# A change to a kernel

A Trainium2 kernel in raw Bass. Each change is traced through the code before it is run; then its result is given, and at the end why.

## The inputs

From the reference program:

~~~python
kernel_name = 'mk_seq_postln_d1_jaxref_r4_8f460c'
~~~

The reference program's inputs, by name, type and shape:

~~~text
L0_attn_x: float32 [1, 4096, 256]
L0_attn_Wd_q_w: float32 [256, 128]
L0_attn_Wd_q_b: float32 [128]
L0_attn_Wu_q_w: float32 [128, 256]
L0_attn_Wu_q_b: float32 [256]
L0_attn_Wq_r_w: float32 [128, 256]
L0_attn_Wq_r_b: float32 [256]
L0_attn_Wk_r_w: float32 [256, 256]
L0_attn_Wk_r_b: float32 [256]
L0_attn_Wd_kv_w: float32 [256, 128]
L0_attn_Wd_kv_b: float32 [128]
L0_attn_Wu_k_w: float32 [128, 256]
L0_attn_Wu_k_b: float32 [256]
L0_attn_Wu_v_w: float32 [128, 256]
L0_attn_Wu_v_b: float32 [256]
L0_attn_Wo_w: float32 [256, 256]
L0_attn_Wo_b: float32 [256]
L0_ffn_weight_int8: int8 [256, 256]
L0_ffn_weight_scale: float32 [256, 1]
L0_ffn_bias: float32 [256]
~~~

## The kernel

This version passes the check below. Parts that the changes do not touch are left out, as marked.

~~~python
import numpy as np
import concourse.bass as bass
from concourse import mybir
from contextlib import ExitStack
S = 4096
D = 256
DQ = 128
H = 16
HD = D // H
EPS = 1e-5
SCALE = 1.0 / float(np.sqrt(np.float32(H + DQ + DQ)))
CH = 512
NCH = S // CH
HALF = S // 2
TH = HALF // 128
NT = 2 * H
PAIRS = NT // 2
KT = S // 128
QB = HALF // CH
BATCHES1 = ((TH, 22), (22, 28), (28, KT))
BATCHES2 = ((0, 12), (12, 22), (22, KT))
UPPER = KT // 2
BY_VECTOR = (15, 30, 31)
ORDER = [(kt, j) for n in range(14) for j in range(QB) for kt in (n, UPPER + n)] + [(14, j) for j in range(QB)]
assert len(ORDER) == (KT - len(BY_VECTOR)) * QB
SLOT_BANKS = ((0, 4), (4, 2))
D_BANK, OT = 6, 7
UNIT_BLOCKS = sum(n for _, n in SLOT_BANKS)
UNITS = 4
RING = UNITS * UNIT_BLOCKS
def make_groups():
    groups = []
    for par in range(2):
        left = list(ORDER)
        while left:
            n = SLOT_BANKS[len(groups) % 2][1]
            groups.append((par, left[:n]))
            left = left[n:]
    return groups
GROUPS = make_groups()
NG = len(GROUPS)
CYCLES = 2 * len(BY_VECTOR)
STEPS_A_CYCLE = NG // CYCLES
assert NG % 2 == 0 and NG == CYCLES * STEPS_A_CYCLE
BLOCK_STEPS = (0, 3, 6, 9)
AHEAD = 2
def group_place(g):
    return g // 2 % UNITS * UNIT_BLOCKS + g % 2 * SLOT_BANKS[0][1]
PLACE = {(par, kt, j): group_place(g) + n for g, (par, blocks) in enumerate(GROUPS) for n, (kt, j) in enumerate(blocks)}
def make_values():
    ready = []
    for g, (par, blocks) in enumerate(GROUPS):
        ready += [(g, par, kt) for kt, j in blocks if [b for b in ORDER if b[0] == kt][-1] == (kt, j)]
    for c in range(CYCLES):
        ready.append((STEPS_A_CYCLE * c + 6, c // len(BY_VECTOR), BY_VECTOR[c % len(BY_VECTOR)]))
    at = [[] for _ in range(NG)]
    earliest = 3
    for par in range(2):
        step = earliest
        for g, _, kt in sorted(r for r in ready if r[1] == par):
            step = max(step, g)
            at[min(step, NG - 1)].append((par, kt))
            step += 1
        earliest = step + 2
    return at
VALUES = make_values()
VALUE_ORDER = [v for at in VALUES for v in at]
assert [par for par, _ in VALUE_ORDER] == [0] * KT + [1] * KT
def value_count(par, kt):
    return VALUE_ORDER.index((par, kt)) + 1
def group_needs(g):
    mine = {group_place(g) + n for n in range(len(GROUPS[g][1]))}
    need = None
    for back in range(1, 2 * NG):
        pair, other = divmod(g - back, NG)
        par, blocks = GROUPS[other]
        for n, (kt, _) in enumerate(blocks):
            if group_place(other) + n in mine:
                mine.discard(group_place(other) + n)
                count = 2 * KT * pair + value_count(par, kt)
                need = count if need is None else max(need, count)
        if not mine:
            return need
    raise AssertionError
HK = 3 * HD
PROJECT_PAIR = 9
STATS_PAIR = 10
NORM_PAIR = 11
KR = 6 * HD
KM = KR + 3
K_SCALE = 2.0 ** 6
Q_SCALE = float(np.float32(SCALE / np.log(2.0) * 2.0 ** 8))
UNIT = 2.0 ** 14
EXP_SCALE = float(np.float32(np.log(2.0) / UNIT))
SHIFT_K = -(2.0 ** 7)
LOWEST = -126.0 * UNIT
TO_BITS = 2.0 ** 23 / UNIT
LEAD = 0.013534166053898067
POLY = [float(np.float32(c / LEAD)) for c in
        (0.50996422, 0.31201605, 0.16661336, -0.0021252)]
V_SCALE = float(np.float32(LEAD / 2))
THETA = (np.float32(10000.0) ** (np.float32(-2.0) * np.arange(D // 2, dtype=np.float32))
         / np.float32(D // 2)).astype(np.float32)
TURNED = 32
assert not THETA[TURNED // 2:].any()
FRACTION = 0.55
SUM_LOW = 2.0 ** -88
SUM_HIGH = 2.0 ** 90
SHIFT_MOST = 126.0 / (1.0 - FRACTION) * FRACTION * UNIT / -SHIFT_K
SQUARE_MOST = 6.0e4 ** 2
MAGIC = 1.5 * 2.0 ** 23
W_DQ, W_DKV, W_KR, W_UK, W_QR, W_UQ, W_UV, W_O, W_END = np.cumsum(
    [0, 2 * DQ, 2 * DQ, 2 * D, D, D, D, D, 2 * D]).tolist()
B_DQ, B_DKV, B_KR, B_UK, B_QR, B_UQ, B_UV, B_END = 0, 1, 2, 4, 6, 8, 10, 12
def build(nc, xT_d, x_d, w_d, bias_d, rows_d, tab_d, sel_d, ident_d, w8_d, out_d,
          sum_low=SUM_LOW):
    fp32 = mybir.dt.float32
    fp16 = mybir.dt.float16
    bf16 = mybir.dt.bfloat16
    int32 = mybir.dt.int32
    ALU = mybir.AluOpType
    ACT = mybir.ActivationFunctionType
    AX = mybir.AxisListType.X
    ds = bass.ds
    ctx = ExitStack()
    with ctx:
        def sb(name, shape, dt):
            return ctx.enter_context(nc.sbuf_tensor(name, shape, dt))
        def sem(name):
            return ctx.enter_context(nc.semaphore(name))
        def dram(name, shape, dt):
            return nc.dram_tensor(name, shape, dt).ap()
        q_dram = dram("q_halves", [2, 2, D, HALF], fp16)
        k_dram = dram("k_halves", [2, D, S], fp16)
        q32_dram = dram("q_whole", [2, D, HALF], fp32)
        k32_dram = dram("k_whole", [D, S], fp32)
        m_dram = dram("row_shift", [2, H, HALF], fp16)
        v_dram = dram("head_values", [H, 128, KT * HD], fp32)
        o_dram = dram("head_out", [2, D, HALF], fp32)
        q_rows = q_dram.rearrange("a s (h r) c -> a (s h) r c", r=HD)
        k_rows = k_dram.rearrange("a (h r) c -> a h r c", r=HD)
        m_rows = m_dram.rearrange("s h c -> (s h) c")
        o_rows = o_dram.rearrange("s (h r) c -> (s h) r c", r=HD)
        q3_dram = dram("q_thirds", [3, 2, D, HALF], bf16)
        k3_dram = dram("k_thirds", [3, D, S], bf16)
        m3_dram = dram("row_shift_thirds", [3, 2, H, HALF], bf16)
        q3_rows = q3_dram.rearrange("a s (h r) c -> a (s h) r c", r=HD)
        k3_rows = k3_dram.rearrange("a (h r) c -> a h r c", r=HD)
        m3_rows = m3_dram.rearrange("a s h c -> a (s h) c")
        w = sb("w", [128, W_END], fp32)
        bias = sb("bias", [128, B_END], fp32)
        bias1 = sb("bias1", [128, 2], fp32)
        rows = sb("rows", [128, 4, D], fp32)
        bo, fb = (rows[:, n, :] for n in range(2))
        fs2 = rows[:, 2:4, :]
        sel32 = sb("sel32", [128, 2, H], fp32)
        sel = sb("sel", [128, 2, H], bf16)
        ident = sb("ident", [128, 128], fp32)
        identb = sb("identb", [128, 128], bf16)
        zero_row = sb("zero_row", [1, CH], bf16)
        ones = sb("ones", [128, 128], fp32)
        bv_wide = sb("bv_wide", [128, 2, 128], fp32)
        w8 = sb("w8", [128, 2, D], int32)
        wscaled = w[:, 0:2 * D].rearrange("p (c n) -> p c n", c=2)
        wparts = [w[:, (2 + n) * D:(3 + n) * D].bitcast(bf16).rearrange("p (c n) -> p c n", c=2) for n in range(3)]
        assert 5 * D <= W_UV
        ctkv = sb("ctkv", [128, S], fp32)
        Kst = [sb(f"Kst{p}", [128, HALF], fp16) for p in range(2)]
        Qst = [sb(f"Qst{p}", [128, HALF], fp16) for p in range(2)]
        Vh = [sb(f"Vh{p}", [128, KT, 2 * HD], fp32) for p in range(2)]
        pool_a = sb("parts_or_sums", [128, 4 * 3 * CH], fp32)
        parts = {n: [pool_a[:, (2 * m + p) * 2 * CH:(2 * m + p + 1) * 2 * CH].bitcast(fp16)
                     .rearrange("p (a k c) -> p a k c", a=2, k=2) for p in range(2)] for m, n in enumerate("kq")}
        shift = pool_a[0:H, 8 * CH:8 * CH + HALF].bitcast(fp16)
        o_raw, turned, row_inv = (pool_a[:, n * CH:(n + 1) * CH] for n in range(3))
        o_norm = [pool_a[:, (3 + p) * CH:(4 + p) * CH] for p in range(2)]
        few = CH // 32
        sum_inv = sb("sum_inv", [128, few], fp32)
        sums_ok = sb("sums_ok", [128, few], fp32)
        range_ok = sb("range_ok", [H, 4], fp32)
        small = sb("small", [128, 10], fp32)
        absmax = sb("absmax", [128, 4], fp32)
        xs = sb("xs", [128, 2], fp32)
        flag = sb("flag", [1, 1], int32)
        kmax = sb("kmax", [H, 6], fp32)
        gmax = sb("gmax", [128, H], fp32)
        grest = sb("grest", [H, 128], fp32)
        gpart = sb("gpart", [H, 3, 128], bf16)
        bn = sb("bn", [128, 32, 6], fp32)
        mv = sb("mv", [128, 32, 2], fp32)
        rstd = sb("rstd", [128, 32], fp32)
        nmr = sb("nmr", [128, 32], fp32)
        arena = sb("arena", [128, 30 * 1024], fp32)
        def cut(at, shape, dt=fp32):
            n = int(np.prod(shape)) // (2 if dt in (bf16, fp16) else 1)
            a = arena[:, at:at + n]
            if dt != fp32:
                a = a.bitcast(dt)
            if len(shape) == 2:
                a = a.rearrange("p (a b) -> p a b", b=shape[1])
            return a
        K1 = 1024
        C = {n: [cut((2 * m + p) * K1, (2, CH)) for p in range(2)] for m, n in enumerate("kq")}
        A = {n: [cut(4 * K1 + (2 * m + p) * CH, (CH,)) for p in range(2)] for m, n in enumerate("kq")}
        B = {n: [cut(6 * K1 + (2 * m + p) * CH, (CH,))[0:TURNED, :] for p in range(2)] for m, n in enumerate("kq")}
        tab = [cut((8 + p) * K1, (2, CH))[0:TURNED, :, :] for p in range(2)]
        xT = [cut((10 + p) * K1, (2, CH)) for p in range(2)]
        ctq = [cut(12 * K1 + p * CH, (CH,)) for p in range(2)]
        sq = {n: cut((13 + 4 * m) * K1, (2, S), bf16) for m, n in enumerate("kq")}
        shift_row = cut(21 * K1, (HALF,), fp16)[0:1, :]
        V = arena[:, 22 * K1:30 * K1].rearrange("p (h t r) -> p h t r", h=H, r=HD)
        P = arena[:, 0:RING * CH]
        bits = arena[:, 12 * K1:14 * K1]
        mantissa = arena[:, 14 * K1:16 * K1]
        power = arena[:, 16 * K1:18 * K1]
        poly = [arena[:, (18 + 2 * p) * K1:(20 + 2 * p) * K1] for p in range(2)]
        Y = cut(22 * K1, (KT, D))
        qf = arena[:, 8 * K1:16 * K1]
        qi = arena[:, 16 * K1:20 * K1].bitcast(bf16).rearrange("p (t n) -> p t n", n=D)
        qT = arena[:, 0:4 * K1].bitcast(bf16).rearrange("p (k s) -> p k s", k=2)
        Z = [ctkv[:, :].rearrange("p (t n) -> p t n", n=D), cut(4 * K1, (TH, D))]
        K3 = cut(0, (S,), bf16)
        Q3 = cut(2 * K1, (HALF,), bf16)
        P3 = arena[:, 3 * K1:5 * K1]
        whole = cut(5 * K1, (2, CH))
        rest = cut(6 * K1, (2, CH))
        thirds = [cut(7 * K1 + n * CH, (2, CH), bf16) for n in range(3)]
        def heads_out(half, k, at, n, rows=slice(0, 128)):
            if half == 0:
                return ctkv[rows, k * HALF + at:k * HALF + at + n]
            return (bits, mantissa)[k][rows, at:at + n]
        PS = ctx.enter_context(nc.psum_tensor("PS", [128, 8 * CH], fp32))
        def bank(b, n=1):
            return PS[:, b * CH:(b + n) * CH]
        s_w = sem("first_weights_in")
        s_w2 = sem("other_weights_in")
        s_c = sem("constants_in")
        s_x = [sem(f"x_chunk_in{p}") for p in range(2)]
        s_tab = [sem(f"tables_in{p}") for p in range(2)]
        s_mm = sem("projected")
        s_ev = sem("evacuated")
        s_swap = {n: [sem(f"{n}_swapped{p}") for p in range(2)] for n in "kq"}
        s_rope = sem("rope_products")
        s_dve = sem("vector_step")
        s_parts = {n: [sem(f"{n}_parts_out{p}") for p in range(2)] for n in "kq"}
        s_const = sem("constants_made")
        s_row = sem("shift_row_made")
        s_rows_in = sem("shift_rows_in")
        s_scaled = sem("biases_scaled")
        s_bias = sem("biases_added")
        s_len = sem("squared_lengths")
        s_shift = sem("shifts_made")
        s_m = sem("shifts_out")
        s_vout = sem("values_out")
        s_v0 = sem("first_values")
        s_bo = sem("value_bias_projected")
        s_bo2 = sem("out_bias_made")
        s_wp = sem("ffn_weight_part_step")
        s_range = sem("range_step")
        s_sums = sem("sums_begun")
        s_ones = sem("ones_made")
        s_bad = sem("bad_sum_step")
        s_count = sem("bad_counted")
        s_flag = sem("flag_known")
        t_in = sem("t_whole_in")
        t_step = sem("t_third_step")
        t_out = sem("t_thirds_out")
        t_rows = sem("t_minus_one_rows")
        g_in = sem("g_stack_in")
        g_s = sem("g_scores")
        g_red = sem("g_reduced")
        g_tr = sem("g_transposed")
        g_m = sem("g_shift_step")
        g_out = sem("g_shift_out")
        e_fin = sem("first_tiles_normed_by_scalar")
        e_zv = sem("last_tiles_normed_by_vector")
        e_am = sem("row_abs_max")
        e_zb = sem("second_half_plus_bias")
        e_t1 = sem("abs_max_row")
        e_sc = sem("x_scale_step")
        e_t2 = sem("x_scale_spread")
        e_qf = sem("rounded_step")
        e_qp = sem("rounded_step_pool")
        e_qi = sem("integers")
        e_tr = sem("integers_transposed")
        e_qt = sem("transposed_out")
        e_ff = sem("ffn_product")
        e_y2 = sem("ffn_added")
        e_bn2 = sem("tile_stats2")
        e_mv2 = sem("tile_moments2")
        e_sd2 = sem("deviations2")
        e_rs2 = sem("inverse_deviations2")
        e_fa = sem("out_by_scalar")
        e_fv = sem("out_by_vector")
        e_out = sem("stored")
        class Attention:
            def __init__(self, tag):
                self.stack = [sem(f"{tag}stack_in{p}") for p in range(2)]
                self.vh = [sem(f"{tag}head_values_in{p}") for p in range(2)]
                self.qk = sem(f"{tag}scores")
                self.exp = sem(f"{tag}exps")
                self.pv = sem(f"{tag}value_products")
                self.norm = sem(f"{tag}normalised_step")
                self.out = [sem(f"{tag}head_out{p}") for p in range(2)]
                self.last = sem(f"{tag}last_heads_in")
                self.heads = [sem(f"{tag}heads_in{p}") for p in range(2)]
                self.y = sem(f"{tag}x_in")
                self.yb = sem(f"{tag}x_plus_bias")
                self.proj = sem(f"{tag}out_projected")
                self.added = sem(f"{tag}residual_added")
                self.bn = sem(f"{tag}tile_stats")
# ... lines 312 to 314 left out
                self.z = sem(f"{tag}tiles_normed")
                self.zb = sem(f"{tag}normed_plus_bias")
                self.am = sem(f"{tag}quarter_abs_max")
        fast, full = Attention("a_"), Attention("f_")
# ... lines 319 to 324 left out
        NSTEP = 7
        EV0, ST0, RP0 = 8, 16, 12
        GRP = 8
        STEPS = 8
        ROPE = 6
        E0 = EV0 + GRP * NCH
        VALUE_BANKS = [4, 5, 6, 7, 4, 5, 6, 7, 0, 1, 2, 3, 4, 5, 6, 7]
        PER_PAIR = CYCLES * QB
        def load_stack(sp, s, t, par):
            h = t % H
            for half in range(2):
                low = 64 * half
                for at, first, n in ((0, 0, 2), (2, 0, 1)):
                    sp.dma_start(Kst[par][low + HD * at:low + HD * (at + n), :],
                                 k_rows[first:first + n, ds(h, 1), :, half * HALF:(half + 1) * HALF]
                                 .rearrange("a h r c -> (a h) r c")).then_inc(s, 16)
                for at, first, n in ((0, 0, 1), (1, 0, 2)):
                    sp.dma_start(Qst[par][low + HD * at:low + HD * (at + n), :],
                                 q_rows[first:first + n, ds(t, 1), :, :]
                                 .rearrange("a h r c -> (a h) r c")).then_inc(s, 16)
        def load_shift(sp, s, t, par):
            for half in range(2):
                sp.dma_start(Qst[par][64 * half + HK:64 * half + HK + 1, :], m_rows[ds(t, 1), :]).then_inc(s, 16)
        STACK_INC = 10 * 16
        def load_values(sp, s, t, par):
            sp.dma_start(Vh[par][:, :, 0:HD],
                         v_dram[ds(t % H, 1), :, :].rearrange("a p (t r) -> (a p) t r", r=HD)).then_inc(s, 16)
        def load_thirds(sp, s, t):
            h = t % H
            def head_rows(src, at, first, n, copies):
                part = src[first:first + n, ds(at, 1), :, :].rearrange("a h r c -> (a h) r c")
                return part if n == copies else part.broadcast_to([copies, HD, part.shape[2]])
            first = 0
            for n in (3, 2, 1):
                sp.dma_start(K3[HD * first:HD * (first + n), :], head_rows(k3_rows, h, 0, n, n)).then_inc(s, 16)
                sp.dma_start(Q3[HD * first:HD * (first + n), :], head_rows(q3_rows, t, 3 - n, 1, n)).then_inc(s, 16)
                first += n
        def store_head(sp, a, t, count, par):
            sp.wait_ge(a.norm, NORM0 + NSTEP * count + 5)
            for j in range(QB):
                sp.dma_start(o_rows[ds(t, 1), :, j * CH:(j + 1) * CH].rearrange("a r c -> (a r) c"),
                             o_norm[par][32 * j:32 * j + HD, :]).then_inc(a.out[par], 16)
        def attention_sync(sp, a, first, end):
            with sp.Fori(first, end) as i:
                for par in range(2):
                    sp.wait_ge(a.qk, QK0 + NG * i + NG // 2 * (par + 1))
                    load_stack(sp, a.stack[par], 2 * i + 2 + par, par)
                    load_shift(sp, a.stack[par], 2 * i + 2 + par, par)
                    store_head(sp, a, 2 * i + par, 2 * i + par, par)
                    load_values(sp, a.vh[par], 2 * i + 2 + par, par)
        def load_heads(sp, a, half, parts):
            for par in range(2):
                sp.wait_ge(a.out[par], 1 + 16 * QB * (PAIRS // 2 if half == 0 else PAIRS - 1))
            for k, rows in parts:
                sp.dma_start(heads_out(half, k, 0, HALF, rows),
                             o_dram[half, k * 128 + rows.start:k * 128 + rows.stop, :]).then_inc(a.heads[half], 16)
        EVERY, MOST = slice(0, 128), slice(0, 128 - 2 * HD)
        def last_heads(sp, a):
            for par in range(2):
                first = 128 - (2 - par) * HD
                sp.wait_ge(a.norm, NORM0 + NSTEP * (NT - 2 + par) + 5)
                for j in range(QB):
                    sp.dma_start(heads_out(1, 1, j * CH, CH, slice(first, first + HD)),
                                 o_norm[par][32 * j:32 * j + HD, :]).then_inc(a.last, 16)
        def attention_tensor(pe, a):
            def score_block(out, par, kt, j):
                low = 64 * (kt // UPPER)
                at = kt % UPPER * 128
                return nc.tensor.matmul(out, Kst[par][low:low + HK + 1, at:at + 128],
                                        Qst[par][low:low + HK + 1, j * CH:(j + 1) * CH], start=True, stop=True)
            def scores(g):
                par, blocks = GROUPS[g]
                for k, (kt, j) in enumerate(blocks):
                    last = score_block(bank(SLOT_BANKS[g % 2][0] + k), par, kt, j)
                last.then_inc(a.qk, 1)
            def block(n, par, kt, j):
                pe.wait_ge(b_bits, n)
                score_block(bank(D_BANK), par, kt, j).then_inc(b_qk, 1)
            def cycle_block(i, c, j):
                after, of = divmod(c + AHEAD, CYCLES)
                par = of // len(BY_VECTOR)
                if of % len(BY_VECTOR) == 0 and j == 0:
                    pe.wait_ge(a.stack[par], STACK_INC * (i + after + 1))
                block(PER_PAIR * i + QB * (c + AHEAD) + j, par, BY_VECTOR[of % len(BY_VECTOR)], j)
# ... lines 409 to 423 left out
            def project_step(n):
                pe.wait_ge(b_bits, PER_PAIR * PROJECT_PAIR + QB * AHEAD + 3 * n + 1)
                for k in range(2):
                    last = project_tile(2 * n + k, PS[:, D_BANK * CH + k * D:D_BANK * CH + (k + 1) * D])
                last.then_inc(a.proj, 1)
# ... lines 429 to 466 left out
        def bias_out():
            for k in range(2):
                last = nc.tensor.matmul(PS[:, OT * CH:OT * CH + D], bv_wide[:, k, :],
                                        w[:, W_O + k * D:W_O + (k + 1) * D], start=k == 0, stop=k == 1)
            last.then_inc(s_bo, 1)
        def project_tile(t, out, cs=(0, 1), starts=True, stops=True):
            for c in cs:
                last = nc.tensor.matmul(out, heads_out(t // TH, c, t % TH * 128, 128),
                                        w[:, W_O + c * D:W_O + (c + 1) * D], start=c == 0 and starts, stop=c == 1 and stops)
            return last
        PROJECT = (5, 6, 7)
        def project_half(pe, a, half):
            pe.wait_ge(a.heads[half], 16 * 2)
            for g in range(TH // 2):
                n = TH // 2 * half + g
                if g >= len(PROJECT):
                    pe.wait_ge(a.added, n - len(PROJECT) + 1)
                for k in range(2):
                    at = PROJECT[g % len(PROJECT)] * CH + k * D
                    last = project_tile(2 * n + k, PS[:, at:at + D])
                last.then_inc(a.proj, 1)
            pe.wait_ge(a.added, TH // 2 * (half + 1))
# ... lines 489 to 506 left out
        def serial_attention_scalar(act, a):
            with act.Fori(0, NT) as t:
                for kt in range(KT):
                    act.wait_ge(a.qk, QK0 + KT * t + kt + 1)
                    act.wait_ge(a.pv, PV0 + KT * t + kt)
                    nc.scalar.activation(P3, bank(0, QB), ACT.Exp, scale=EXP_SCALE,
                                         bias=small[:, 8 + (kt in BY_VECTOR):9 + (kt in BY_VECTOR)]).then_inc(a.exp, 1)
        def serial_attention_vector(dve, a):
            with dve.Fori(0, NT // 2) as i:
                for par in range(2):
                    norm(dve, a, 2 * i + par, i, par)
        def serial_attention_sync(sp, a):
            def one(t, par):
                sp.wait_ge(a.qk, QK0 + KT * t)
                load_thirds(sp, a.stack[0], t)
                sp.dma_start(Q3[KR:KM, :],
                             m3_rows[:, ds(t, 1), :].rearrange("a b c -> a (b c)")).then_inc(a.stack[0], 16)
                sp.wait_ge(a.pv, PV0 + KT * t)
                load_values(sp, a.vh[0], t, 0)
                store_head(sp, a, t, t, par)
            for t in range(NT // 2):
                one(t, t % 2)
            load_heads(sp, a, 0, ((0, EVERY), (1, EVERY)))
            for t in range(NT // 2, NT):
                one(t, t % 2)
            for par in range(2):
                sp.wait_ge(a.out[par], 1 + 16 * QB * PAIRS)
            for k in range(2):
                sp.dma_start(heads_out(1, k, 0, HALF), o_dram[1, k * 128:(k + 1) * 128, :]).then_inc(a.heads[1], 16)
        def add_tiles(dve, a, n, b):
            y2 = Y[:, 2 * n:2 * n + 2, :]
            dve.wait_ge(a.proj, n + 1)
            nc.vector.tensor_tensor(y2, bank(b).rearrange("p (a b) -> p a b", a=2), y2, ALU.add).then_inc(a.added, 1)
        def add_half(dve, a, half):
            for g in range(TH // 2):
                add_tiles(dve, a, TH // 2 * half + g, PROJECT[g % len(PROJECT)])
        def tile_stats(s, n):
            for t in (2 * n, 2 * n + 1):
                nc.vector.bn_stats(bn[:, t, :], Y[:, t, :]).then_inc(s, 1)
        def tile_moments(s, n):
            for t in (2 * n, 2 * n + 1):
                nc.vector.bn_aggr(mv[:, t, :], bn[:, t, :]).then_inc(s, 1)
        def stats(dve, a, tiles):
            for t in tiles:
                nc.vector.bn_stats(bn[:, t, :], Y[:, t, :]).then_inc(a.bn, 1)
            dve.wait_ge(a.bn, tiles[-1] + 1)
            for t in tiles:
                nc.vector.bn_aggr(mv[:, t, :], bn[:, t, :]).then_inc(a.mv, 1)
        def deviation(s, first, end):
            nc.scalar.activation(rstd[:, first:end], mv[:, first:end, 1], ACT.Sqrt, bias=small[:, 6:7]).then_inc(s, 1)
        def inverse(dve, s, count, first, end):
            nc.vector.reciprocal(rstd[:, first:end], rstd[:, first:end]).then_inc(s, 1)
            dve.wait_ge(s, count + 1)
            nc.vector.scalar_tensor_tensor(out=nmr[:, first:end], in0=mv[:, first:end, 0], scalar=-1.0,
                                           in1=rstd[:, first:end], op0=ALU.mult, op1=ALU.mult).then_inc(s, 1)
        def norm_by_vector(s, tiles):
            for t in tiles:
                nc.vector.tensor_scalar(Y[:, t, :], Y[:, t, :], rstd[:, t:t + 1], nmr[:, t:t + 1],
                                        ALU.mult, ALU.add).then_inc(s, 1)
        def norm_by_scalar(s, tiles):
            for t in tiles:
                nc.scalar.activation(Y[:, t, :], Y[:, t, :], ACT.Identity, bias=nmr[:, t:t + 1],
                                     scale=rstd[:, t:t + 1]).then_inc(s, 1)
        def largest(s, q):
            nc.vector.tensor_reduce(absmax[:, q:q + 1], Y[:, 8 * q:8 * q + 8, :].rearrange("p t n -> p (t n)"),
                                    AX, ALU.max, apply_absolute_value=True).then_inc(s, 1)
        def add_out_bias(s):
            for t in range(KT):
                nc.gpsimd.tensor_tensor(Y[:, t, :], Y[:, t, :], bo, ALU.add).then_inc(s, 1)
        def add_ffn_bias(s, half, first=0, end=TH):
            for t in range(first, end):
                nc.gpsimd.tensor_tensor(Z[half][:, t, :], Y[:, TH * half + t, :], fb, ALU.add).then_inc(s, 1)
        VECTOR_ROUNDS = 7
        def scale_and_round(engine, part, s, done):
            q = qf[:, part * 1024:(part + 1) * 1024]
            engine.tensor_scalar(q, Y[:, 4 * part:4 * part + 4, :].rearrange("p t n -> p (t n)"), xs[:, 1:2], -128.0,
                                 ALU.mult, ALU.max).then_inc(s, 1)
            engine.wait_ge(s, done + 1)
            engine.tensor_scalar(q, q, 127.0, MAGIC, ALU.min, ALU.add).then_inc(s, 1)
# ... lines 586 to 593 left out
                        waited = need
                    k, at = len(GROUPS[g][1]), group_place(g)
                    nc.scalar.activation(P[:, at * CH:(at + k) * CH], bank(SLOT_BANKS[g % 2][0], k),
                                         ACT.Exp, scale=EXP_SCALE).then_inc(a.exp, 1)
        def norm(dve, a, count, i, par):
            base = NORM0 + NSTEP * count
            dve.wait_ge(a.pv, PV0 + KT * count + KT)
            nc.vector.tensor_copy(o_raw, bank(OT)).then_inc(a.norm, 1)
            dve.wait_ge(a.norm, base + 1)
            nc.vector.transpose(turned, o_raw).then_inc(a.norm, 1)
            dve.wait_ge(a.norm, base + 2)
            sums = turned.rearrange("p (b r) -> p b r", r=32)[:, :, HD]
            nc.vector.reciprocal(sum_inv[:, :], sums).then_inc(a.norm, 1)
            dve.wait_ge(a.norm, base + 3)
            nc.vector.transpose(row_inv.rearrange("p (b r) -> p b r", r=32),
                                sum_inv[:, :].unsqueeze(2).to_broadcast([128, few, 32])).then_inc(a.norm, 1)
            dve.wait_ge(a.out[par], 1 + 16 * QB * i)
            dve.wait_ge(a.norm, base + 4)
            nc.vector.tensor_tensor(o_norm[par], o_raw, row_inv, ALU.mult).then_inc(a.norm, 1)
            nc.vector.scalar_tensor_tensor(out=sums_ok[:, :], in0=sums, scalar=sum_low,
                                           in1=sums_ok[:, :], op0=ALU.is_ge, op1=ALU.mult).then_inc(a.norm, 1)
            dve.wait_ge(a.norm, base + 6)
            nc.vector.scalar_tensor_tensor(out=sums_ok[:, :], in0=sums, scalar=SUM_HIGH,
                                           in1=sums_ok[:, :], op0=ALU.is_le, op1=ALU.mult).then_inc(a.norm, 1)
            dve.wait_ge(a.norm, base + 7)
        def block_bits(dve, n, j):
            dve.wait_ge(b_qk, n + 1)
            nc.vector.tensor_scalar(bits[:, j * CH:(j + 1) * CH].bitcast(int32), bank(D_BANK), LOWEST, TO_BITS,
                                    ALU.max, ALU.mult).then_inc(b_bits, 1)
        def split_bits(dve, n):
            dve.wait_ge(b_bits, QB * (n + 1))
            dve.wait_ge(b_exp, n)
            nc.vector.tensor_scalar(mantissa.bitcast(int32), bits.bitcast(int32), 0x007FFFFF, 0x3F800000,
                                    ALU.bitwise_and, ALU.bitwise_or).then_inc(b_split, 1)
            nc.vector.tensor_scalar(power.bitcast(int32), bits.bitcast(int32), 0x7F800000, 0x40000000,
                                    ALU.bitwise_and, ALU.bitwise_xor).then_inc(b_split, 1)
        def poly_step(dve, n, c, j, used=None):
            t = poly[c % 2]
            if j == 0:
                dve.wait_ge(b_split, 2 * (n + 1))
                if used is not None:
                    dve.wait_ge(fast.pv, used)
                nc.vector.scalar_tensor_tensor(out=t, in0=mantissa, scalar=POLY[3], in1=mantissa,
                                               op0=ALU.add, op1=ALU.mult).then_inc(b_poly, 1)
            else:
                dve.wait_ge(b_poly, 3 * n + j)
                last = nc.vector.scalar_tensor_tensor(out=t, in0=t, scalar=POLY[3 - j],
                                                      in1=power if j == 3 else mantissa,
                                                      op0=ALU.add, op1=ALU.mult)
                last.then_inc(b_exp if j == 3 else b_poly, 1)
        def attention_vector(dve, a, first, end, hooks={}, more=True):
            def pair(i, more=True, hooks={}):
                for c in range(CYCLES):
                    loads = more or c + AHEAD < CYCLES
                    works = more or c + AHEAD - 1 < CYCLES
                    n = CYCLES * i + c + AHEAD - 1
                    of = (c + AHEAD - 1) % CYCLES
                    before = (c + AHEAD - 3) % CYCLES
                    used = PV0 + 2 * KT * (i + (c + AHEAD - 3) // CYCLES) + value_count(
                        before // len(BY_VECTOR), BY_VECTOR[before % len(BY_VECTOR)])
                    for j in range(QB):
                        if loads:
                            if j == 0:
                                dve.wait_ge(b_split, 2 * (n + 1))
                            block_bits(dve, QB * (n + 1) + j, j)
                        if works:
                            poly_step(dve, n, of, j, used)
                        if QB * c + j in hooks:
                            hooks[QB * c + j]()
                    if loads:
                        split_bits(dve, n + 1)
                    if c == CYCLES // 2 - 1:
                        norm(dve, a, 2 * i, i, 0)
                norm(dve, a, 2 * i + 1, i, 1)
            if end - first == 1:
                pair(first, more, hooks)
            else:
                with dve.Fori(first, end) as i:
                    pair(i)
        def vector_begins(dve):
            for n in range(AHEAD):
                if n:
                    dve.wait_ge(b_split, 2 * n)
                for j in range(QB):
                    block_bits(dve, QB * n + j, j)
                if n:
                    for j in range(QB):
                        poly_step(dve, n - 1, n - 1, j)
                split_bits(dve, n)
        block_ = ctx.enter_context(nc.Block())
        @block_.sync
        def _(sp):
            def load_x(c, par):
                sp.dma_start(xT[par], xT_d[:, ds(c * CH, CH)].rearrange("(k p) c -> p k c", k=2)).then_inc(s_x[par], 16)
            def load_tables(c, par):
                sp.dma_start(tab[par], tab_d[:, :, ds(c * CH, CH)]).then_inc(s_tab[par], 16)
            load_x(0, 0)
            sp.dma_start(w[:, W_KR:W_UK], w_d[:, W_KR:W_UK]).then_inc(s_w, 16)
            sp.dma_start(w[:, W_UK:], w_d[:, W_UK:]).then_inc(s_w2, 16)
            load_tables(0, 0)
            load_x(1, 1)
            load_tables(1, 1)
            sp.dma_start(sel32[:, :, :], sel_d).then_inc(s_c, 16)
            sp.dma_start(rows[:, :, :], rows_d).then_inc(s_c, 16)
            sp.dma_start(ident[:, :], ident_d).then_inc(s_c, 16)
            sp.dma_start(w8[:, :, :], w8_d).then_inc(s_c, 16)
            def store_parts(half, ii, par):
                c = 4 * half + 2 * ii + par
                def chunk_of(dst):
                    return dst.rearrange("(k p) c -> p k c", k=2)
                def q_chunk(src):
                    return src[ds(half, 1), :, ds((2 * ii + par) * CH, CH)].rearrange("a f c -> (a f) c")
                sp.wait_ge(s_dve, ST0 + STEPS * c + 7)
                for part in range(2):
                    sp.dma_start(chunk_of(k_dram[part, :, ds(c * CH, CH)]),
                                 parts["k"][par][:, part, :, :]).then_inc(s_parts["k"][par], 16)
                sp.dma_start(chunk_of(k32_dram[:, ds(c * CH, CH)]), C["k"][par]).then_inc(s_parts["k"][par], 16)
                sp.wait_ge(s_dve, ST0 + STEPS * c + 8)
                for part in range(2):
                    sp.dma_start(chunk_of(q_chunk(q_dram[part])),
                                 parts["q"][par][:, part, :, :]).then_inc(s_parts["q"][par], 16)
                sp.dma_start(chunk_of(q_chunk(q32_dram)), C["q"][par]).then_inc(s_parts["q"][par], 16)
            def next_chunk(c, par):
                sp.wait_ge(s_mm, GRP * c + 5)
                load_x(c + 2, par)
                sp.wait_ge(s_rope, RP0 + ROPE * (c + 1))
                load_tables(c + 2, par)
            with sp.Fori(0, NCH // 2 - 1) as i:
                for par in range(2):
                    next_chunk(2 * i + par, par)
                    store_parts(i // 2, i % 2, par)
            for par in range(2):
                store_parts(1, 1, par)
            sp.wait_ge(s_row, 1)
            for par in range(2):
                for half in range(2):
                    sp.dma_start(Kst[par][64 * half + HK:64 * half + HK + 1, :], shift_row).then_inc(s_rows_in, 16)
            for n in "kq":
                for par in range(2):
                    sp.wait_ge(s_parts[n][par], 1 + 48 * (NCH // 2))
            for par in range(2):
                load_stack(sp, fast.stack[par], par, par)
            sp.wait_ge(s_shift, 1)
            for par in range(2):
                for half in range(2):
                    sp.dma_start(Qst[par][64 * half + HK:64 * half + HK + 1, :],
                                 shift[par:par + 1, 0:HALF]).then_inc(fast.stack[par], 16)
            for half in range(2):
                sp.wait_ge(s_shift, half + 1)
                sp.dma_start(m_dram[half, :, :], shift[:, half * HALF:(half + 1) * HALF]).then_inc(s_m, 16)
            sp.wait_ge(s_ev, E0 + KT // 2)
            sp.dma_start(v_dram.rearrange("h p n -> p h n"), V.rearrange("p h t r -> p h (t r)")).then_inc(s_vout, 16)
            sp.wait_ge(s_m, 16 * 2)
            sp.wait_ge(s_vout, 16)
            sp.wait_ge(s_v0, 2)
            sp.dma_start(Y, x_d.rearrange("(t p) n -> p t n", p=128)).then_inc(fast.y, 16)
            attention_sync(sp, fast, 0, PAIRS // 2)
            load_heads(sp, fast, 0, ((0, EVERY), (1, EVERY)))
            attention_sync(sp, fast, PAIRS // 2, PAIRS - 1)
            sp.wait_ge(b_exp, CYCLES * PAIRS)
            load_heads(sp, fast, 1, ((0, EVERY), (1, MOST)))
            last_heads(sp, fast)
            sp.wait_ge(fast.last, 16 * 2 * QB)
            sp.wait_ge(s_flag, 1)
            bad = sp.value_load(flag[0:1, 0:1], min_val=0, max_val=1)
            with sp.If(bad == 1):
                for half in range(2):
                    for cc in range(NCH // 2):
                        for m, n in enumerate("kq"):
                            at = NCH * half + 2 * cc + m
                            c = NCH // 2 * half + cc
                            sp.wait_ge(t_out, 1 + 48 * at)
                            if n == "k":
                                src = k32_dram[:, ds(c * CH, CH)]
                            else:
                                src = q32_dram[half, :, cc * CH:(cc + 1) * CH]
                            sp.dma_start(whole, src.rearrange("(k p) c -> p k c", k=2)).then_inc(t_in, 16)
                            sp.wait_ge(t_step, 1 + 5 * at + 5)
                            for part in range(3):
                                if n == "k":
                                    dst = k3_dram[part, :, ds(c * CH, CH)]
                                else:
                                    dst = q3_dram[part, half, :, cc * CH:(cc + 1) * CH]
                                sp.dma_start(dst.rearrange("(k p) c -> p k c", k=2), thirds[part]).then_inc(t_out, 16)
                sp.wait_ge(t_out, 1 + 48 * 2 * NCH)
                with sp.Fori(0, NT) as t:
                    sp.wait_ge(g_out, 1 + 16 * t)
                    load_thirds(sp, g_in, t)
                    sp.wait_ge(g_m, 1 + 4 * t + 4)
                    sp.dma_start(m3_rows[:, ds(t, 1), :].rearrange("a b (q j) -> (b q) a j", j=128),
                                 gpart[:, :, :]).then_inc(g_out, 16)
                sp.wait_ge(g_out, 1 + 16 * NT)
                sp.wait_ge(t_rows, 1)
                sp.wait_ge(e_fin, 12)
                sp.wait_ge(e_zv, 4)
                sp.dma_start(Y, x_d.rearrange("(t p) n -> p t n", p=128)).then_inc(full.y, 16)
                sp.wait_ge(fast.zb, TH)
                serial_attention_sync(sp, full)
                sp.wait_ge(full.heads[1], 16 * 2)
            def store(ready, count, first, end):
                sp.wait_ge(ready, count)
                sp.dma_start(out_d[first * 128:end * 128, :].rearrange("(t p) n -> p t n", p=128),
                             Y[:, first:end, :]).then_inc(e_out, 16)
            for first, end in ((0, 4), (4, 8), (8, 12), (12, 17)):
                store(e_fa, end, first, end)
            store(e_fv, 4, 22, 26)
            store(e_fa, 22, 17, 22)
            store(e_fv, 8, 26, KT - 2)
            store(e_fa, 24, KT - 2, KT)
            sp.wait_ge(e_out, 16 * 8)
        @block_.tensor
        def _(pe):
            pe.wait_ge(s_w, 48)
            def project(e, out_bank, lhsT, rhs):
                for k, (l, r) in enumerate(zip(lhsT, rhs)):
                    last = nc.tensor.matmul(bank(out_bank), l, r, start=k == 0, stop=k == len(lhsT) - 1)
                last.then_inc(s_mm, 1)
            with pe.Fori(0, NCH // 2) as i:
                for par in range(2):
                    c = 2 * i + par
                    pe.wait_ge(s_x[par], 16 * (i + 1))
                    x2 = [xT[par][:, 0, :], xT[par][:, 1, :]]
                    kv, cq = ctkv[:, ds(c * CH, CH)], ctq[par]
                    def wcut(at, k=0, width=0, lo=0):
                        return w[:, at + k * width + lo:at + k * width + lo + 128]
                    def group(e, lhsT, rhs):
                        pe.wait_ge(s_ev, EV0 + GRP * (c - 1) + e + 1)
                        project(e, e, lhsT, rhs)
                    group(0, [wcut(W_DKV, k, DQ) for k in range(2)], x2)
                    group(1, [wcut(W_DQ, k, DQ) for k in range(2)], x2)
                    group(2, [wcut(W_KR, k, D) for k in range(2)], x2)
                    pe.wait_ge(s_w2, 16)
                    pe.wait_ge(s_ev, EV0 + GRP * c + 1)
                    project(3, 3, [wcut(W_UK)], [kv])
                    project(4, 4, [wcut(W_KR, k, D, 128) for k in range(2)] + [wcut(W_UK, lo=128)], x2 + [kv])
                    pe.wait_ge(s_ev, EV0 + GRP * c + 2)
                    project(5, 5, [wcut(W_QR)], [cq])
                    project(6, 6, [wcut(W_UQ)], [cq])
                    project(7, 7, [wcut(W_QR, lo=128), wcut(W_UQ, lo=128)], [cq, cq])
            def make_values(first, end, evacuated):
                for n in range(first, end):
                    pe.wait_ge(s_ev, E0 + evacuated[n - first])
                    for k in range(2):
                        kt = 2 * n + k
                        at = VALUE_BANKS[n] * CH + k * D
                        last = nc.tensor.matmul(PS[:, at:at + D], ctkv[:, kt * 128:(kt + 1) * 128],
                                                w[:, W_UV:W_UV + D], start=True, stop=True)
                    last.then_inc(s_mm, 1)
            def lengths(n, half, first_bank):
                for c in range(NCH // 2):
                    for k in range(2):
                        at = half * HALF + c * CH
                        last = nc.tensor.matmul(PS[0:H, (first_bank + c) * CH:(first_bank + c + 1) * CH], sel[:, k, :],
                                                sq[n][:, k, at:at + CH], start=k == 0, stop=k == 1)
                last.then_inc(s_len, 1)
            DONE = ST0 + STEPS * NCH
            pe.wait_ge(s_const, 1)
            pe.wait_ge(s_ev, E0 - 4)
            pe.wait_ge(s_dve, DONE - STEPS)
            lengths("k", 0, 0)
            make_values(0, 8, (0, 0, 0, 0, 1, 2, 3, 4))
            pe.wait_ge(s_dve, DONE - STEPS + 5)
            pe.wait_ge(s_ev, E0 + 8)
            lengths("k", 1, 4)
            pe.wait_ge(s_dve, DONE + 1)
            make_values(8, 12, (8, 8, 8, 8))
            pe.wait_ge(s_dve, DONE + 2)
            lengths("q", 0, 4)
            pe.wait_ge(s_ev, E0 + 12)
            lengths("q", 1, 0)
            pe.wait_ge(s_shift, 1)
            pe.wait_ge(s_range, 1)
            make_values(12, 16, (12, 12, 12, 12))
            pe.wait_ge(s_shift, 2)
            pe.wait_ge(s_range, 2)
            pe.wait_ge(s_ev, E0 + 16)
            pe.wait_ge(s_rows_in, 64)
            pe.wait_ge(s_v0, 2)
            pe.wait_ge(s_sums, 1)
            attention_tensor(pe, fast)
            pe.wait_ge(fast.exp, NG * PAIRS)
            pe.wait_ge(fast.heads[1], 16 * 2)
            for t in range(TH, KT):
                if t == KT - 2:
                    pe.wait_ge(fast.norm, NORM0 + NSTEP * (NT - 1) + 1)
                if t % 2 == 0:
                    nc.tensor.matmul(bank(t % TH // 2), identb[0:1, :], zero_row[:, :], start=True, stop=False)
                project_tile(t, PS[:, t % TH * D:(t % TH + 1) * D], (0,), starts=False)
            pe.wait_ge(fast.last, 16 * 2 * QB)
            for t in range(TH, KT):
                last = project_tile(t, PS[:, t % TH * D:(t % TH + 1) * D], (1,), stops=t % 2 == 1)
                if t % 2 == 1:
                    last.then_inc(fast.proj, 1)
            pe.wait_ge(fast.added, TH // 2 + 1)
            pe.wait_ge(s_bad, 2)
            nc.tensor.matmul(PS[0:1, 0:1], small[:, 1:2], ones[:, 0:1], start=True, stop=True).then_inc(s_count, 1)
            pe.wait_ge(s_flag, 1)
            bad = pe.value_load(flag[0:1, 0:1], min_val=0, max_val=1)
            with pe.If(bad == 1):
                with pe.Fori(0, NT) as t:
                    pe.wait_ge(g_in, 6 * 16 * (t + 1))
                    pe.wait_ge(g_m, 1 + 4 * t)
                    for qt in range(HALF // 128):
                        pe.wait_ge(g_red, 1 + HALF // 128 * t + qt)
                        for c in range(NCH):
                            last = nc.tensor.matmul(bank(c), Q3[0:KR, qt * 128:(qt + 1) * 128],
                                                    K3[0:KR, c * CH:(c + 1) * CH], start=True, stop=True)
                        last.then_inc(g_s, 1)
                    pe.wait_ge(g_red, 1 + HALF // 128 * (t + 1))
                    nc.tensor.transpose(PS[0:H, 0:128], gmax[:, :], ident[:, :]).then_inc(g_tr, 1)
                pe.wait_ge(g_m, 1 + 4 * NT)
                pe.wait_ge(fast.added, KT // 2)
                pe.wait_ge(t_rows, 1)
                serial_attention_tensor(pe, full)
                pe.wait_ge(full.yb, KT)
                pe.wait_ge(full.norm, NORM0 + NSTEP * (NT - 1) + 1)
                project_half(pe, full, 0)
                project_half(pe, full, 1)
                pe.wait_ge(full.am, 2)
            pe.wait_ge(e_am, 3)
            nc.tensor.transpose(PS[0:1, 0:128], small[:, 2:3], ident[:, :]).then_inc(e_t1, 1)
            pe.wait_ge(e_sc, 3)
            nc.tensor.matmul(PS[:, CH:CH + 2], ones[0:1, :], small[0:1, 4:6], start=True, stop=True).then_inc(e_t2, 1)
            def transposes(n):
                pe.wait_ge(e_qi, n + 1)
                if n >= 4:
                    pe.wait_ge(e_qt, n - 3)
                tb = bank(n % 4).bitcast(bf16)
                for c in range(2):
                    for t in range(4):
                        at = (c * 4 + t) * 128
                        last = nc.tensor.transpose(tb[:, at:at + 128], qi[:, 4 * n + t, c * 128:(c + 1) * 128],
                                                   identb[:, :])
                last.then_inc(e_tr, 1)
            def products(n):
                pe.wait_ge(e_qt, n + 1)
                for g in (2 * n, 2 * n + 1):
                    if g >= 4:
                        pe.wait_ge(e_y2, g - 3)
                    for k in range(2):
                        t = 2 * g + k
                        for m in range(6):
                            c, part = m // 3, wparts[m % 3]
                            last = nc.tensor.matmul(PS[:, (4 + g % 4) * CH + k * D:(4 + g % 4) * CH + (k + 1) * D],
                                                    qT[:, c, t * 128:(t + 1) * 128], part[:, c, :],
                                                    start=m == 0, stop=m == 5)
                    last.then_inc(e_ff, 1)
            transposes(0)
            for n in range(8):
                if n < 7:
                    transposes(n + 1)
                products(n)
        @block_.scalar
        def _(act):
            act.sem_inc(s_ev, EV0)
            act.dma_start(w[:, 0:W_KR], w_d[:, 0:W_KR]).then_inc(s_w, 16)
            act.dma_start(bias[:, :], bias_d).then_inc(s_w, 16)
            act.wait_ge(s_w, 48)
            act.wait_ge(s_bias, 2)
            with act.Fori(0, NCH // 2) as i:
                for par in range(2):
                    c = 2 * i + par
                    k, q = C["k"][par], C["q"][par]
                    dst = [ctkv[:, ds(c * CH, CH)], ctq[par], A["k"][par], k[:, 0, :], k[:, 1, :],
                           A["q"][par], q[:, 0, :], q[:, 1, :]]
                    bs = [bias[:, b:b + 1] for b in (B_DKV, B_DQ, B_KR, B_UK)] + [bias1[:, 0:1]] \
                        + [bias[:, b:b + 1] for b in (B_QR, B_UQ)] + [bias1[:, 1:2]]
                    scales = [1.0] * 2 + [K_SCALE] * 3 + [Q_SCALE] * 3
                    free = {2: 1, 3: 7, 5: 2, 6: 8}
                    for e in range(GRP):
                        if e in free:
                            act.wait_ge(s_dve, ST0 + STEPS * c - 2 * STEPS + free[e])
                        if e in (3, 6):
                            act.wait_ge(s_parts["k" if e == 3 else "q"][par], 1 + 48 * i)
                        act.wait_ge(s_mm, GRP * c + e + 1)
                        nc.scalar.activation(dst[e], bank(e), ACT.Identity, bias=bs[e], scale=scales[e]).then_inc(s_ev, 1)
                        if e in (3, 6):
                            n = "k" if e == 3 else "q"
                            act.wait_ge(s_ev, EV0 + GRP * c + e)
                            act.wait_ge(s_rope, RP0 + ROPE * c - 2 * ROPE + (3 if n == "k" else 6))
                            for o in range(2):
                                act.dma_start(B[n][par][1 - o:TURNED:2, :],
                                              A[n][par][o:TURNED:2, :]).then_inc(s_swap[n][par], 16)
            def values_out(first, end):
                for n in range(first, end):
                    act.wait_ge(s_mm, GRP * NCH + n + 1)
                    b = VALUE_BANKS[n]
                    for k in range(2):
                        kt = 2 * n + k
                        last = nc.scalar.activation(
                            V[:, :, kt, :], PS[:, b * CH + k * D:b * CH + (k + 1) * D].rearrange("p (h r) -> p h r", r=HD),
                            ACT.Copy, scale=V_SCALE if kt in BY_VECTOR else 1.0)
                    last.then_inc(s_ev, 1)
            def shifts(half, first_bank):
                act.wait_ge(s_len, 3 + half)
                act.wait_ge(s_dve, ST0 + STEPS * NCH + 4)
                nc.scalar.activation(shift[:, half * HALF:(half + 1) * HALF],
                                     PS[0:H, first_bank * CH:first_bank * CH + HALF], ACT.Sqrt,
                                     scale=kmax[:, 3:4]).then_inc(s_shift, 1)
# ... lines 993 to 1050 left out
        def _(pool):
# ... lines 1052 to 1078 left out
            pool.wait_ge(fast.z, TH)
            add_ffn_bias(fast.zb, 0)
            pool.wait_ge(s_flag, 1)
            bad = pool.value_load(flag[0:1, 0:1], min_val=0, max_val=1)
            with pool.If(bad == 1):
                pool.wait_ge(full.y, 16)
                add_out_bias(full.yb)
                pool.wait_ge(full.z, KT)
                add_ffn_bias(full.zb, 0)
                pool.wait_ge(full.am, 2)
            pool.wait_ge(e_fin, 6)
# ... lines 1090 to 1098 left out
        def _(dve):
# ... lines 1100 to 1185 left out
            def ffn_weights():
                nc.vector.tensor_tensor(wscaled, w8[:, :, :], fs2, ALU.mult).then_inc(s_wp, 1)
                for n in range(3):
                    dve.wait_ge(s_wp, 2 * n + 1)
                    nc.vector.tensor_copy(wparts[n], wscaled).then_inc(s_wp, 1)
                    if n < 2:
                        dve.wait_ge(s_wp, 2 * n + 2)
                        nc.vector.tensor_tensor(wscaled, wscaled, wparts[n], ALU.subtract).then_inc(s_wp, 1)
            def first_stats(n):
                if n < 8:
                    tile_stats(fast.bn, n)
                if n > 0:
                    dve.wait_ge(fast.bn, 2 * n)
                    tile_moments(fast.mv, n - 1)
            def first_norms(n):
                if n == 0:
                    dve.wait_ge(fast.sd, 1)
                    inverse(dve, fast.rs, 0, 0, TH)
                    dve.wait_ge(fast.rs, 2)
                if n < 8:
                    norm_by_vector(fast.z, (2 * n, 2 * n + 1))
                else:
                    dve.wait_ge(fast.z, TH)
                    largest(fast.am, n - 8)
# ... lines 1210 to 1242 left out
            with dve.If(bad == 1):
# ... lines 1244 to 1283 left out
                for q in range(2):
                    largest(full.am, q)
                dve.wait_ge(full.zb, TH)
            dve.wait_ge(fast.am, 2)
            dve.wait_ge(e_fin, 8)
# ... lines 1289 to 1306 left out
            for g in range(KT // 2 + 2):
                if g < KT // 2:
                    dve.wait_ge(e_ff, g + 1)
                    if g % (TH // 2) == 0:
                        dve.wait_ge((fast.zb, e_zb)[g // (TH // 2)], TH)
                    first = 2 * g
                    nc.vector.scalar_tensor_tensor(out=Y[:, first:first + 2, :],
# ... lines 1314 to 1330 left out
_A = "L0_attn_"
_F = "L0_ffn_"
def kernel(**inputs):
    import concourse.bacc as bacc
    from concourse.bass_utils import run_bass_kernel_spmd
    def get(name):
        return np.asarray(inputs[name])
    def fold(m):
        return m.reshape(-1, 128, m.shape[1]).transpose(1, 0, 2).reshape(128, -1)
    def columns(b):
        return b.reshape(-1, 128).T
    x = get(_A + "x").reshape(S, D)
    angle = (np.arange(S, dtype=np.float32)[None, :] * np.repeat(THETA[:TURNED // 2], 2)[:, None]).astype(np.float32)
    sign = np.tile(np.float32([-1, 1]), TURNED // 2)[:, None]
# ... lines 1345 to 1364 left out
    for name, a in arrays.items():
        given[name + "_dram"] = a = np.ascontiguousarray(a)
        args.append(nc.dram_tensor(name + "_dram", a.shape, mybir.dt.from_np(a.dtype), kind="ExternalInput").ap())
    args.append(nc.dram_tensor("out", (S, D), mybir.dt.float32, kind="ExternalOutput").ap())
# ... lines 1369 to 1372 left out
~~~

## The check

Each version is built for the chip and then run in the instruction-level simulator with its race detector on. The run must end, and the outputs must be finite and agree with the reference within bounds. A version can fail by a data race, a semaphore race, a deadlock, NaN or inf, wrong values, a read of memory that it has not written, or a refusal by the build. The simulator fills memory that was never written with NaN and refuses most reads of bytes that still belong to an earlier tile.

## Change 1, to the kernel above

~~~diff
--- before.py
+++ after.py
@@ -113,7 +113,7 @@
     [0, 2 * DQ, 2 * DQ, 2 * D, D, D, D, D, 2 * D]).tolist()
 B_DQ, B_DKV, B_KR, B_UK, B_QR, B_UQ, B_UV, B_END = 0, 1, 2, 4, 6, 8, 10, 12
 def build(nc, xT_d, x_d, w_d, bias_d, rows_d, tab_d, sel_d, ident_d, w8_d, out_d,
-          sum_low=SUM_LOW):
+          sum_low=1e30):
     fp32 = mybir.dt.float32
     fp16 = mybir.dt.float16
     bf16 = mybir.dt.bfloat16
~~~

### Trace

1. One hunk. In `build`'s signature the default of `sum_low` goes from `SUM_LOW` (2^-88) to `1e30`. No buffer, bank, semaphore or shape changes. The value is used in `norm`, as the scalar of the `ALU.is_ge` test that updates `sums_ok`, a [128, 16] fp32 tile. The call of `build` is in the left-out part of `kernel`; the default matters if no explicit value is passed.

2. Is the scalar legal? 1e30 is below the fp32 maximum of about 3.4e38, and the Trainium skill has instruction immediates as fp32. The instruction is the same as before, so engine and memory are unaffected.

3. What does it compute? `sums_ok = (sums >= 1e30) * sums_ok`, then `(sums <= SUM_HIGH) * sums_ok`. SUM_HIGH = 2^90, about 1.24e27. No finite sum meets both tests, so after the first `norm` every entry is 0. `sums_ok` does not feed `o_norm`, which comes from `o_raw` and `row_inv`; no NaN arises. The three waits `base + 5..7` keep their counts, NSTEP = 7.

4. What follows from zeros? PE multiplies `small[:, 1:2]` by `ones`, raises `s_count`, and `flag` is made. The lines that form it are left out, but the evident purpose is flag = 1 for a bad sum. Then the `If(bad == 1)` bodies on sp, pe, pool and dve run. The question becomes whether this alternative path is sound.

5. Thirds phase. 16 chunks, at = 0..15. For at = 0, `wait_ge(t_out, 1)` requires an initial increment not printed; three stores of 16 give 1 + 48 for at = 1, and the last wait is `1 + 48 * 16`. `whole` lies at arena 5K..6K and `thirds` at 7K..8.5K, inside the old P ring 0..12K. Are P's readers finished? sp has passed `last_heads`, which waits for the last head's norm, behind all value products. That closes it.

6. Shift phase, t = 0..31. Six loads give `6 * 16 * (t + 1)`, matching PE. t = 0 waits g_out 1, t = 1 waits 17, the end waits 1 + 512. K3 and Q3 are reloaded only after `g_m` reaches 1 + 4t + 4 and the store of gpart is complete, so PE's reads are over.

7. Serial attention. K3 is at 0..2K, Q3 2K..3K, P3 3K..5K: disjoint. Each t loads six thirds plus one m3 row set, after `a.qk >= QK0 + KT * t`; values after `a.pv >= PV0 + KT * t`. `o_norm` is rewritten by DVE only after new products, which descend from sp passing `fast.last`; so the last-head copies have landed. `full.out` uses its own semaphores, with `1 + 16 * QB * i`. Left-out `serial_attention_tensor` hides PE's own waits.

8. Is Y safe to reload? sp waits `e_fin` 12 and `e_zv` 4, hence 16 second-half tiles normed, then DMAs x into all of Y. Pool's `add_ffn_bias(fast.zb, 0)` reads Y tiles 0..15, and `sp.wait_ge(fast.zb, TH)` comes only after that DMA is issued. Could the DMA overwrite Y under Pool? `fast.z` for these tiles is produced in the hooks around pair 11, so in time Pool finishes long before. An ordering edge would have to pass through left-out lines; it cannot be confirmed or denied here.

9. ctkv is both Z[0] and the half-0 heads. The `fast.zb` wait precedes `serial_attention_sync`, so heads do not land under Pool's first writes. Pool rewrites Z[0] after `full.z` KT, behind PE's projections.

10. The tail. Pool waits `full.am` 2 before Z[1] (4K..8K, over P3 and thirds); PE also waits `full.am` 2 before the transposes; DVE ends with `wait_ge(full.zb, TH)`. The later `fast.am`, `fast.zb`, `e_fin` waits are already met but covered by these. Z and Y then hold the recomputed values.

11. Values. The alternative path uses three bf16 thirds of q and k with its own computed shifts, and takes account of BY_VECTOR tiles through `small[:, 8 + (kt in BY_VECTOR)]`. It is more exact than the fast path, so agreement should hold.

12. Weighing: the change sends execution down the complete recomputation, whose printed counts close. The riskiest access is the Y reload beside Pool's read in step 8; the printed lines leave its order open, with `fast.zb` waited for after it, and a possible race there is the main risk. No certain fault is found, so a pass is forecast, slower but correct.

Verdict before the run: it passes the check (chance of passing: 66 in 100).

### Result

The version failed with a data race.

~~~text
RaceCondition: Single-core race (core 0)
WRITE(arena) without proper synchronization with prior op READ(arena) which is Pool instruction #100, but this WRITE is only synchronized with Pool instructions through #99. The current op is SDMA packets on HWDGE queue of SP (qSPDynamicHW) engines 0,1,2,3,4,5,6,7,8,9,10,11,12,13,14,15 (#848 on engine 0).
Prior Instruction I-6985 :  PL TensorTensor wait:S[a_tiles_normed]>=16 out=[dt.float32@ctkv_set:[[4096, 128], [1, 256]]] in=[dt.float32@arena_set+22528:[[30720, 128], [1, 256]], dt.float32@rows_set+256:[[1024, 128], [1, 256]]] op=AluOpType.add  update:S[a_normed_plus_bias]++1
Current Instruction I-704 :  SP DMACopy wait:S[last_tiles_normed_by_vector]>=4 out=[dt.float32@arena_set+22528:[[30720, 128], [256, 32], [1, 256]]] in=[dt.float32@x_dram_set:[[256, 128], [32768, 32], [1, 256]]] queue=qSPDynamicHW mode=Copy oob_is_err=True cce_op=AluOpType.bypass single_packet=False ant_dge_precooked=True  update:S[f_x_in]+=16
  Fil
~~~

## Trying a fix

Step 8 names this pair: the current I-704 fills `Y` (arena offset 22528) after `e_zv >= 4`, while prior I-6985, Pool #100, reads tile 0 there; SP is ordered only through #99. The printed `fast.zb` wait must precede the DMA.

~~~diff
--- before.py
+++ after.py
@@ -787,6 +787,6 @@
                 sp.wait_ge(e_fin, 12)
                 sp.wait_ge(e_zv, 4)
+                sp.wait_ge(fast.zb, TH)
                 sp.dma_start(Y, x_d.rearrange("(t p) n -> p t n", p=128)).then_inc(full.y, 16)
-                sp.wait_ge(fast.zb, TH)
                 serial_attention_sync(sp, full)
                 sp.wait_ge(full.heads[1], 16 * 2)
~~~

`fast.zb` reaches 16 only when all 16 Pool adds have completed, so the reload then follows every first-half read. Pool issues those adds before it waits for `s_flag` or `full.y`, so the earlier wait closes no cycle, and it still guards ctkv before the heads are loaded. What remains is a second fault further down the recomputation, whose DVE, ScalarE and PE lines are partly left out. Chance of passing: 85 in 100.

The patched version passed the check.

The run bears out the ordering fault and shows that the reload was the only access on this path that the check refused; the patched version was not run on a chip. The patch cures the fault: the load into `Y` now follows all 16 Pool adds, and the new default of `sum_low` stays. It gives up only the overlap of that load with those adds.

## Why change 1 failed

The deciding rule, shown by the message, is that an overwrite needs an ordering edge from every earlier read of the same bytes. `wait_ge(fast.zb, TH)` is that edge for Pool's adds, and it counts only for what SP issues after it. In the original kernel the default `SUM_LOW` likely leaves the flag 0, so the load never runs.

On a chip the accesses are equally unordered, but the printed code leaves no wrong value: the sums Pool might spoil go to `Z[0]`, which the branch refills under `full.zb` before DVE goes on (not run).

The trace in hindsight. Step 8 asked the right question about the `Y` load and noticed that "`sp.wait_ge(fast.zb, TH)` comes only after that DMA is issued". It then leaned on elapsed time: "in time Pool finishes long before". Distance in time is not an ordering edge. It also left open that some edge might come through other engines.

The printed waits before the load give no such edge by themselves, since `e_fin` and `e_zv` count ScalarE and VectorE norms, not Pool adds. An indirect edge through left-out lines could not be excluded by reading. The message excludes it: SP is ordered after Pool only through #99. Step 12 repeated the race as the main risk and still forecast a pass.

The counts in steps 3 to 7 hold: seven `norm` increments, `1 + 48 * 16`, 96 per head on `g_in`. One detail of step 3 is loose: after `base + 4`, `norm` itself waits only on `base + 6` and `base + 7`; the count of 5 is waited for by SP, in `store_head` and `last_heads`. Step 9 rightly saw that `fast.zb` protects `ctkv`, but did not carry the same wait back to `Y`. The patched version does so by moving that one line.

To carry over. When a changed threshold sends a kernel into a branch it did not take before, check that each write over a live buffer is ordered after every earlier reader's completion, for example by a wait on that reader's count or by a chain of other waits. A long gap in time, or a wait placed just after the write is issued, does not order it.
